# A change to a kernel

A Trainium2 kernel in Tile for eight cores. Each change is traced through the code before it is run; then its result is given, and at the end why.

## The inputs

From the reference program:

~~~python
kernel_name = 'mk_seq_postln_d1_jaxref_r8_83b021'
~~~

The reference program's inputs, by name, type and shape, before any split over the cores:

~~~text
L0_attn_embeddings: bfloat16 [8, 512, 128]
L0_attn_W_Q: bfloat16 [128, 128]
L0_attn_W_K: bfloat16 [128, 128]
L0_attn_W_V: bfloat16 [128, 128]
L0_ffn_gate_w: bfloat16 [128, 8]
L0_ffn_gate_b: bfloat16 [8]
L0_ffn_w1: bfloat16 [8, 128, 512]
L0_ffn_b1: bfloat16 [8, 512]
L0_ffn_w2: bfloat16 [8, 512, 128]
L0_ffn_b2: bfloat16 [8, 128]
L0_ffn_ln_g: bfloat16 [128]
L0_ffn_ln_b: bfloat16 [128]
~~~

## The kernel

This version passes the check below.

~~~python
import concourse.bass as bass
import concourse.tile as tile
from concourse import mybir
from concourse.libnrt import (
    PhysicalAddress,
    get_dma_mask_from_physical,
    logical_to_physical_core_id,
)
F32 = mybir.dt.float32
BF16 = mybir.dt.bfloat16
ALU = mybir.AluOpType
ACT = mybir.ActivationFunctionType
AX = mybir.AxisListType
ET = mybir.EngineType
NEG = -1.0e30
EPS = 1e-5
TEMP = 0.9
def input_shard_spec():
    return {"L0_attn_embeddings": (("core_a", "core_b", "hbm"), None, None)}
def _bcast(ap, parts):
    a = ap.unsqueeze(0)
    return a.broadcast_to([parts, *a.shape[1:]])
def kernel(tc, ins, outs):
    nc = tc.nc
    V, S, T, G = nc.vector, nc.scalar, nc.tensor, nc.gpsimd
    emb = ins["L0_attn_embeddings"]
    out = outs[0]
    scale = 1.0 / float(128.0) ** 0.5
    with (
        tc.sbuf_pool(name="const", bufs=1) as cp,
        tc.sbuf_pool(name="work", bufs=4) as wk,
        tc.sbuf_pool(name="hid", bufs=6) as hp,
        tc.psum_pool(name="ps", bufs=1) as ps,
    ):
        uid = [0]
        def bank(n):
            uid[0] += 1
            return ps.tile([128, 512], F32, name=f"b{uid[0]}", offset=2048 * n)
        def bankh(n):
            uid[0] += 1
            return ps.tile([128, 1024], BF16, name=f"b{uid[0]}", offset=2048 * n)
        def big(n):
            uid[0] += 1
            return ps.tile([128, 2, 512], F32, name=f"b{uid[0]}", offset=4096 * n)
        x_sb = cp.tile([128, 4, 128], BF16, name="x_sb")
        wq = cp.tile([128, 128], BF16, name="wq")
        wk_ = cp.tile([128, 128], BF16, name="wk")
        wva = cp.tile([128, 144], BF16, name="wva")
        gw = cp.tile([128, 8], BF16, name="gw")
        gb = cp.tile([128, 8], BF16, name="gb")
        w1 = cp.tile([128, 8, 512], BF16, name="w1")
        w1p = cp.tile([128, 8, 512], BF16, name="w1p")
        w2 = cp.tile([128, 8, 4, 128], BF16, name="w2")
        b2 = cp.tile([16, 2, 128], BF16, name="b2")
        lng = cp.tile([128, 128], BF16, name="lng")
        lnb = cp.tile([128, 128], BF16, name="lnb")
        w1d = ins["L0_ffn_w1"]
        w2d = ins["L0_ffn_w2"]
        def load_w1(es):
            nc.sync.dma_start(out=w1[:, es], in_=w1d[es].rearrange("e d f -> d e f"))
        def load_w2(es):
            nc.sync.dma_start(out=w2[:, es], in_=w2d[es].rearrange("e (p q) d -> p e q d", q=4))
        V.memset(b2[:], 0.0)
        nc.sync.dma_start(out=x_sb[:], in_=emb[0].rearrange("(c p) d -> p c d", p=128))
        nc.sync.dma_start(out=wq[:], in_=ins["L0_attn_W_Q"][:, :])
        nc.sync.dma_start(out=wk_[:], in_=ins["L0_attn_W_K"][:, :])
        nc.sync.dma_start(out=wva[:, 0:128], in_=ins["L0_attn_W_V"][:, :])
        nc.sync.dma_start(out=gw[:], in_=ins["L0_ffn_gate_w"][:, :])
        load_w1(slice(0, 1))
        row = cp.tile([128, 7, 512], BF16, name="row")
        def load_row(es):
            nc.sync.dma_start(out=row[:, es.start - 1:es.stop - 1], in_=_bcast(w1d[es, 127, :], 128))
        for es in (slice(1, 3), slice(3, 6)):
            load_row(es)
            load_w1(es)
            if es.start == 1:
                nc.sync.dma_start(out=gb[:], in_=_bcast(ins["L0_ffn_gate_b"][:], 128))
        load_w1(slice(6, 8))
        nc.sync.dma_start(out=w1p[127:128].rearrange("o e f -> o (e f)"),
                          in_=ins["L0_ffn_b1"][:, :].rearrange("e f -> (e f)").unsqueeze(0))
        load_w2(slice(0, 2))
        load_row(slice(6, 8))
        load_w2(slice(2, 4))
        load_w2(slice(4, 8))
        for k in range(2):
            nc.sync.dma_start(out=b2[8 * k:8 * k + 8, k], in_=ins["L0_ffn_b2"][:, :])
        nc.sync.dma_start(out=lnb[:], in_=_bcast(ins["L0_ffn_ln_b"][:], 128))
        nc.sync.dma_start(out=lng[:], in_=_bcast(ins["L0_ffn_ln_g"][:], 128))
        gath = [cp.tile([128, 7, 128], BF16, name=f"gath{c}") for c in range(4)]
        groups = [list(range(8))]
        with (
            tc.collective(replica_groups=groups, shared_outs=[g[:] for g in gath], sems=4) as cc,
            tc.manual_schedule(engines={ET.PE, ET.Activation, ET.DVE, ET.Pool}),
        ):
            recv = cc.sems
            negones = cp.tile([128, 128], BF16, name="negones")
            V.memset(negones[:], -1.0)
            ident = cp.tile([128, 128], BF16, name="ident")
            V.memset(ident[:], 0.0)
            dummy = cp.tile([128, 1], F32, name="dummy")
            V.memset(dummy[:], 0.0)
            S.activation(dummy[:], dummy[:], ACT.Exp)
            G.affine_select(out=ident[:], in_=ident[:], compare_op=ALU.not_equal, fill=1.0,
                            base=0, pattern=[[-1, 128]], channel_multiplier=1)
            wide = negones[:].unsqueeze(1).broadcast_to([128, 2, 128])
            wt = bank(7)
            def warm(k):
                for _ in range(k):
                    T.matmul(wt[:, 0:256].rearrange("p (a b) -> p a b", b=128), negones[:], wide)
            warm(10)
            maskq = cp.tile([128, 128], BF16, name="maskq")
            V.memset(maskq[:], 0.0)
            G.affine_select(out=maskq[:], in_=maskq[:], compare_op=ALU.is_ge, fill=NEG,
                            base=0, pattern=[[-1, 128]], channel_multiplier=1)
            maskk = cp.tile([128, 128], BF16, name="maskk")
            V.memset(maskk[:], 0.0)
            G.affine_select(out=maskk[:], in_=maskk[:], compare_op=ALU.is_ge, fill=NEG,
                            base=0, pattern=[[1, 128]], channel_multiplier=-1)
            a0 = cp.tile([128, 128], BF16, name="a0")
            G.affine_select(out=a0[:], in_=ident[:], compare_op=ALU.not_equal, fill=-1.0,
                            base=-127, pattern=[[0, 128]], channel_multiplier=1)
            ones = cp.tile([128, 128], BF16, name="ones")
            V.memset(ones[:], 1.0)
            mhalf = cp.tile([128, 1], F32, name="mhalf")
            V.memset(mhalf[:], -0.5)
            va = cp.tile([128, 4, 137], BF16, name="va")
            V.memset(va[:, :, 136:137], 1.0)
            x1b = cp.tile([128, 4, 128], BF16, name="x1b")
            V.memset(x1b[:, :, 127:128], 1.0)
            tieb = cp.tile([128, 8], F32, name="tieb")
            for e in range(8):
                V.memset(tieb[:, e:e + 1], -1e-6 * e)
            xt = cp.tile([128, 512], BF16, name="xt")
            qt = cp.tile([128, 512], BF16, name="qt")
            kt = cp.tile([128, 512], BF16, name="kt")
            for a in range(2):
                xt_ps = bankh(a)
                hs = slice(a * 256, a * 256 + 256)
                for b in range(2):
                    T.transpose(xt_ps[:, b * 128:(b + 1) * 128], x_sb[:, 2 * a + b, :], ident[:])
                (V.tensor_copy if a == 0 else S.copy)(xt[:, hs], xt_ps[:, 0:256])
            warm(2)
            for a in range(2):
                hs = slice(a * 256, a * 256 + 256)
                q_ps = bank(2 + 2 * a)
                T.matmul(q_ps[:, 0:256], wq[:], xt[:, hs])
                S.copy(qt[:, hs], q_ps[:, 0:256])
                k_ps = bank(3 + 2 * a)
                T.matmul(k_ps[:, 0:256], wk_[:], xt[:, hs])
                V.tensor_copy(kt[:, hs], k_ps[:, 0:256])
            xe = cp.tile([128, 4, 136], F32, name="xe")
            G.tensor_copy(xe[:, :, 0:128], x_sb[:])
            sp = [None] * 4
            m = [wk.tile([128, 1], F32, name="m") for _ in range(4)]
            dg = [wk.tile([128, 128], BF16, name="dg") for _ in range(4)]
            pt = [wk.tile([128, 512], BF16, name="pt") for _ in range(4)]
            def qi(i):
                return qt[:, i * 128:(i + 1) * 128]
            def s_mm(i):
                n = (i + 1) * 128
                T.matmul(sp[i][0], qi(i), kt[:, 0:n], start=True, stop=False)
                T.matmul(sp[i][0][:, n - 128:n], ident[:], maskq[:], start=False, stop=True)
            def s_max(i):
                V.reduce_max(m[i][:], sp[i][0], axis=AX.X)
                V.tensor_scalar(dg[i][:], ident[:], m[i][:], None, ALU.mult)
            def st_mm(i):
                st = sp[i][1]
                for j in range(i + 1):
                    sj = st[:, j * 128:(j + 1) * 128]
                    T.matmul(sj, kt[:, j * 128:(j + 1) * 128], qi(i), start=True, stop=False)
                    if j == i:
                        T.matmul(sj, ident[:], maskk[:], start=False, stop=False)
                    T.matmul(sj, negones[:], dg[i][:], start=False, stop=True)
            def exps(i):
                S.activation(pt[i][:, 0:(i + 1) * 128], sp[i][1], ACT.Exp, scale=scale)
            def prep(e, wp):
                T.matmul(wp, a0[:], w1[:, e, :])
            def prep_out(e, wp):
                S.copy(w1p[0:127, e, :], wp[0:127])
            w1q = w1p[:].rearrange("d e (p q) -> d e q p", q=4)
            def s_bank(n, i):
                return bank(n)[:, 0:(i + 1) * 128]
            def prep1(e, n):
                wp = bank(n)
                prep(e, wp[:])
                prep_out(e, wp[:])
            wvt_ps = bankh(6)
            T.transpose(wvt_ps[:, 0:128], wva[:, 0:128], ident[:])
            wvt = cp.tile([128, 128], BF16, name="wvt")
            S.copy(wvt[:], wvt_ps[:, 0:128])
            G.tensor_copy(wva[:, 136:144], gw[:])
            sp[0] = (s_bank(0, 0), s_bank(4, 0))
            sp[1] = (s_bank(1, 1), s_bank(5, 1))
            s_mm(0)
            s_max(0)
            s_mm(1)
            s_max(1)
            sm_ps = bank(6)
            T.matmul(sm_ps[:, 0:8], wvt[:], gw[:])
            T.matmul(sm_ps[:, 8:16], ones[:], gw[:])
            S.copy(wva[:, 128:136], sm_ps[:, 0:8])
            csgb = cp.tile([128, 16], F32, name="csgb")
            S.copy(csgb[:, 0:8], sm_ps[:, 8:16])
            def sub(e):
                G.tensor_tensor(w1p[0:127, e, :], w1[0:127, e, :], row[0:127, e - 1, :], ALU.subtract)
            sub(1)
            sub(2)
            G.tensor_tensor(csgb[:, 8:16], gb[:], tieb[:], ALU.add)
            prep1(0, 7)
            sp[2] = (s_bank(2, 2), s_bank(0, 2))
            s_mm(2)
            s_max(2)
            st_mm(0)
            exps(0)
            def vproj(a):
                v_ps = bank(6 + a)
                for b in range(2):
                    c = 2 * a + b
                    T.matmul(v_ps[:, b * 144:b * 144 + 144], xt[:, c * 128:(c + 1) * 128], wva[:])
                v3 = v_ps[:, 0:288].rearrange("p (b n) -> p b n", b=2)
                S.copy(va[:, 2 * a:2 * a + 2, 0:136], v3[:, :, 0:136])
                S.copy(xe[:, 2 * a:2 * a + 2, 128:136], v3[:, :, 136:144])
            vproj(0)
            st_mm(1)
            exps(1)
            sp[3] = (s_bank(3, 3), s_bank(1, 3))
            s_mm(3)
            y = cp.tile([128, 4, 136], F32, name="y")
            mv = cp.tile([128, 4, 2], F32, name="mv")
            rstd = cp.tile([128, 4], F32, name="rstd")
            x1T = cp.tile([128, 4, 128], BF16, name="x1T")
            logit = cp.tile([128, 4, 8], F32, name="logit")
            m8 = cp.tile([128, 4, 8], F32, name="m8")
            p = cp.tile([128, 4, 8], F32, name="p")
            acc = cp.tile([128, 4, 128], F32, name="acc")
            xb = cp.tile([128, 4, 128], F32, name="xb")
            op = [None] * 4
            def pv(i, n):
                op[i] = bank(n)
                for j in range(i + 1):
                    T.matmul(op[i][:, 0:137], pt[i][:, j * 128:(j + 1) * 128], va[:, j, :],
                             start=(j == 0), stop=(j == i))
            def ln1(i):
                V.scalar_tensor_tensor(y[:, i, :], xe[:, i, :], op[i][:, 136:137], op[i][:, 0:136],
                                       ALU.mult, ALU.add)
                er2 = wk.tile([128, 1], F32, name="er2")
                V.tensor_scalar(er2[:], op[i][:, 136:137], EPS, op[i][:, 136:137], ALU.mult, ALU.mult)
                yield
                bs = wk.tile([128, 6], F32, name="bs")
                V.bn_stats(bs[:], y[:, i, 0:128])
                yield
                V.bn_aggr(mv[:, i, :], bs[:])
                yield
                ve = wk.tile([128, 1], F32, name="ve")
                V.tensor_scalar(ve[:], mv[:, i, 1:2], er2[:], None, ALU.add)
                G.tensor_tensor(rstd[:, i:i + 1], ve[:], mhalf[:], ALU.pow)
                yield
                V.tensor_scalar(x1b[:, i, 0:127], y[:, i, 0:127], mv[:, i, 0:1], rstd[:, i:i + 1],
                                ALU.subtract, ALU.mult)
                yield
            def x1t_mm(i, n, copy):
                tp = bankh(n)
                T.transpose(tp[:, 0:128], x1b[:, i, :], ident[:])
                copy(x1T[:, i, :], tp[:, 0:128])
            def gate(a, n0, n1):
                t2 = slice(2 * a, 2 * a + 2)
                sh = [128, 2, 8]
                cs = csgb[:, 0:8].unsqueeze(1).broadcast_to(sh)
                gbb = csgb[:, 8:16].unsqueeze(1).broadcast_to(sh)
                lg = logit[:, t2, :]
                V.tensor_tensor(lg, cs, mv[:, t2, 0:1].broadcast_to(sh), ALU.mult)
                yield
                V.tensor_tensor(lg, y[:, t2, 128:136], lg, ALU.subtract)
                yield
                V.tensor_tensor(lg, lg, rstd[:, t2].unsqueeze(2).broadcast_to(sh), ALU.mult)
                yield
                V.tensor_tensor(lg, lg, gbb, ALU.add)
                yield
                for i in (2 * a, 2 * a + 1):
                    V.max(m8[:, i, :], logit[:, i, :])
                yield
                nb = wk.tile([128, 2], F32, name="nb")
                V.tensor_tensor(nb[:], m8[:, t2, 0], m8[:, t2, 1], ALU.add)
                kp = wk.tile(sh, F32, name="kp")
                V.tensor_tensor(kp[:], lg, m8[:, t2, 1:2].broadcast_to(sh), ALU.is_ge)
                yield
                z = wk.tile(sh, F32, name="z")
                V.scalar_tensor_tensor(z[:], lg, 2.0, nb[:].unsqueeze(2).broadcast_to(sh), ALU.mult, ALU.subtract)
                th = wk.tile(sh, F32, name="th")
                S.activation(th[:], z[:], ACT.Tanh, scale=0.5 / TEMP)
                yield
                V.tensor_scalar(th[:], th[:], 0.5, 0.5, ALU.mult, ALU.add)
                yield
                V.tensor_tensor(p[:, t2, :], kp[:], th[:], ALU.mult)
                pb = wk.tile([128, 16], BF16, name="pb")
                V.tensor_tensor(pb[:].rearrange("p (a e) -> p a e", a=2), kp[:], th[:], ALU.mult)
                yield
                tp = bankh(n0)
                T.transpose(tp[0:16, 0:128], pb[:], ident[:])
                pT = wk.tile([16, 128], BF16, name="pT")
                (V.tensor_copy if a == 0 else S.copy)(pT[:], tp[0:16, 0:128])
                yield
                bp = bank(n1)
                T.matmul(bp[:, 0:256], pT[:], b2[:].rearrange("k a d -> k (a d)"))
                bpv = bp[:, 0:256].rearrange("p (a d) -> p a d", a=2)
                if a == 0:
                    V.tensor_tensor(acc[:, t2, :], bpv, acc[:, t2, :], ALU.add)
                else:
                    S.copy(acc[:, t2, :], bpv)
                yield
            def resid(i):
                G.tensor_scalar(xb[:, i, :], y[:, i, 0:128], mv[:, i, 0:1], rstd[:, i:i + 1], ALU.subtract, ALU.mult)
                G.tensor_tensor(xb[:, i, :], xb[:, i, :], lnb[:], ALU.add)
            w1q = w1p[:].rearrange("d e (p q) -> d e q p", q=4)
            hps, hsb = {}, {}
            def ffn1(i, a, n):
                for b in range(2):
                    h_ps = bank(2 * n + b)
                    for f in range(4):
                        T.matmul(h_ps[:, f * 128:(f + 1) * 128], w1q[:, 2 * a + b, f, :], x1T[:, i, :])
                    h = hp.tile([128, 512], BF16, name="h")
                    S.activation(h[:], h_ps[:], ACT.Gelu)
                    hsb[i, a, b] = h
            yb = {}
            def ffn2(i, a, n, n2=None):
                y_ps = bank(n)
                yb[i, a] = ys = [y_ps[:, 0:128], y_ps[:, 128:256] if n2 is None else bank(n2)[:, 0:128]]
                for b in range(2):
                    e = 2 * a + b
                    h = hsb[i, a, b]
                    for f in range(4):
                        T.matmul(ys[b], h[:, f * 128:(f + 1) * 128], w2[:, e, f, :],
                                 start=(f == 0), stop=(f == 3))
            def combine(i, a, g=None):
                for b in range(2):
                    e = 2 * a + b
                    if e == 0 and i < 2:
                        V.tensor_scalar(acc[:, i, :], yb[i, a][b], p[:, i, e:e + 1], None, ALU.mult)
                    else:
                        V.scalar_tensor_tensor(acc[:, i, :], yb[i, a][b], p[:, i, e:e + 1],
                                               acc[:, i, :], ALU.mult, ALU.add)
                    if b == 0 and g is not None:
                        go(g)
            epst = cp.tile([128, 1], F32, name="epst")
            V.memset(epst[:], EPS)
            def moments(src):
                bs = wk.tile([128, 6], F32, name="bs")
                V.bn_stats(bs[:], src)
                yield
                mv2 = wk.tile([128, 2], F32, name="mv2")
                V.bn_aggr(mv2[:], bs[:])
                yield
                return mv2
            def rsqrt(mv2):
                ve = wk.tile([128, 1], F32, name="ve")
                G.tensor_scalar(ve[:], mv2[:, 1:2], EPS, None, ALU.add)
                rs2 = wk.tile([128, 1], F32, name="rs2")
                G.tensor_tensor(rs2[:], ve[:], mhalf[:], ALU.pow)
                return rs2
            def finish(i):
                t = wk.tile([128, 128], F32, name="t")
                u = wk.tile([128, 128], F32, name="u")
                res = wk.tile([128, 128], BF16, name="res")
                if i < 3:
                    mv2 = yield from moments(acc[:, i, :])
                    rs2 = rsqrt(mv2)
                    V.scalar_tensor_tensor(u[:], acc[:, i, :], mv2[:, 0:1], lng[:], ALU.subtract, ALU.mult)
                    yield
                    V.scalar_tensor_tensor(t[:], u[:], rs2[:], xb[:, i, :], ALU.mult, ALU.add)
                    yield
                    mv3 = yield from moments(t[:])
                    rs3 = rsqrt(mv3)
                    yield
                    (G if i == 2 else V).tensor_scalar(res[:], t[:], mv3[:, 0:1], rs3[:], ALU.subtract, ALU.mult)
                else:
                    mv2 = yield from moments(acc[:, i, :])
                    sg = wk.tile([128, 1], F32, name="sg")
                    S.activation(sg[:], mv2[:, 1:2], ACT.Sqrt, bias=epst[:])
                    V.scalar_tensor_tensor(u[:], acc[:, i, :], mv2[:, 0:1], lng[:], ALU.subtract, ALU.mult)
                    e2 = wk.tile([128, 1], F32, name="e2")
                    V.tensor_scalar(e2[:], mv2[:, 1:2], EPS, EPS, ALU.add, ALU.mult)
                    V.scalar_tensor_tensor(t[:], xb[:, i, :], sg[:], u[:], ALU.mult, ALU.add)
                    mv3 = yield from moments(t[:])
                    sg3 = wk.tile([128, 1], F32, name="sg3")
                    S.activation(sg3[:], mv3[:, 1:2], ACT.Sqrt, bias=e2[:])
                    rs3 = wk.tile([128, 1], F32, name="rs3")
                    V.reciprocal(rs3[:], sg3[:])
                    V.tensor_scalar(res[:], t[:], mv3[:, 0:1], rs3[:], ALU.subtract, ALU.mult)
                ts = slice(i * 128, (i + 1) * 128)
                for arm in tc.SwitchCoreId([ET.Pool, ET.SP], n=256):
                    rank = arm.logical % 8
                    base = arm.logical - rank
                    if rank:
                        dst = logical_to_physical_core_id(base, arm.node_id_4)
                        pa = PhysicalAddress.from_phys(dst, node_id=arm.node_id_4)
                        cc.remote_dma(
                            gath[i][:, rank - 1], res[:], remote_sem=recv[i], pid=pa.pnc, routing_id=pa.rid,
                            dma_engine_mask=get_dma_mask_from_physical(arm.pa.phys, dst),
                        )
                    else:
                        cc.wait_entry_barrier(synchronizes=[gath[i][:]])
                        nc.sync.dma_start(out=out[0, ts], in_=res[:])
                        inc = sum(
                            get_dma_mask_from_physical(
                                logical_to_physical_core_id(base + k, arm.node_id_4), arm.pa.phys
                            ).bit_count()
                            for k in range(1, 8)
                        )
                        cc.wait_inc(recv[i], inc, acquire=[gath[i][:]])
                        nc.sync.dma_start(out=out[1:8, ts].rearrange("r p d -> p r d"), in_=gath[i][:])
                yield
            def run(*gens):
                live = list(gens)
                while live:
                    for g in list(live):
                        if next(g, g) is g:
                            live.remove(g)
            def some(queue, k):
                while queue and k:
                    if next(queue[0], queue) is queue:
                        queue.pop(0)
                    else:
                        k -= 1
            L = [ln1(i) for i in range(4)]
            def go(g, k=1):
                for _ in range(k):
                    next(g, None)
            vproj(1)
            pv(0, 6)
            st_mm(2)
            exps(2)
            s_max(3)
            pv(1, 7)
            st_mm(3)
            exps(3)
            S.activation(dummy[:], dummy[:], ACT.Gelu)
            go(L[0], 3)
            go(L[1])
            go(L[0])
            go(L[1], 3)
            go(L[0])
            pv(2, 4)
            pv(3, 5)
            go(L[2])
            x1t_mm(0, 2, V.tensor_copy)
            ffn1(0, 0, 0)
            go(L[1])
            for e in range(3, 6):
                sub(e)
            g0, g1 = gate(0, 4, 4), gate(1, 4, 4)
            go(g0)
            go(L[2])
            go(g0)
            go(L[2])
            x1t_mm(1, 3, V.tensor_copy)
            ffn1(1, 0, 1)
            go(g0)
            go(L[3])
            go(g0, 2)
            go(L[2])
            go(g0)
            go(L[3])
            ffn1(0, 1, 0)
            go(g0)
            go(L[3], 2)
            sub(6)
            sub(7)
            ffn2(0, 0, 5)
            go(g0, 2)
            combine(0, 0)
            go(L[2])
            ffn1(1, 1, 1)
            ffn2(1, 0, 6)
            go(g0)
            combine(1, 0)
            go(L[3])
            ffn1(0, 2, 0)
            ffn2(0, 1, 7)
            go(g0)
            x1t_mm(2, 4, V.tensor_copy)
            go(g1)
            combine(0, 1, g1)
            ffn1(1, 2, 1)
            ffn2(1, 1, 5)
            go(g1)
            x1t_mm(3, 4, V.tensor_copy)
            combine(1, 1, g1)
            ffn1(0, 3, 0)
            ffn2(0, 2, 6)
            go(g1)
            combine(0, 2, g1)
            go(g1)
            ffn1(1, 3, 1)
            ffn2(1, 2, 7)
            go(g1)
            combine(1, 2, g1)
            for i in range(4):
                resid(i)
            F = [finish(i) for i in range(4)]
            ffn1(2, 0, 0)
            ffn2(0, 3, 5)
            go(g1)
            combine(0, 3)
            ffn1(2, 1, 1)
            ffn2(1, 3, 6)
            go(g1)
            go(F[0])
            combine(1, 3, F[0])
            ffn1(2, 2, 0)
            ffn2(2, 0, 7)
            go(F[0])
            go(F[1])
            combine(2, 0, F[1])
            ffn1(2, 3, 1)
            ffn2(2, 1, 5)
            go(F[0])
            go(F[1])
            combine(2, 1, F[0])
            ffn1(3, 0, 0)
            ffn2(2, 2, 6)
            go(F[0])
            go(F[1])
            combine(2, 2, F[1])
            go(F[0])
            ffn1(3, 1, 1)
            ffn2(2, 3, 7)
            go(F[1], 2)
            combine(2, 3, F[0])
            ffn1(3, 2, 0)
            ffn2(3, 0, 5)
            go(F[2])
            combine(3, 0, F[2])
            go(F[2])
            ffn1(3, 3, 1)
            S.activation(dummy[:], dummy[:], ACT.Sqrt)
            ffn2(3, 1, 6)
            go(F[1])
            combine(3, 1, F[2])
            ffn2(3, 2, 7)
            go(F[2])
            combine(3, 2, F[2])
            go(F[2])
            ffn2(3, 3, 5, 4)
            combine(3, 3, F[2])
            go(F[3], 20)
~~~

## The check

Each version is built for the chip and then run in the instruction-level simulator with its race detector on. The run must end, and the outputs must be finite and agree with the reference within bounds. A version can fail by a data race, a semaphore race, a deadlock, NaN or inf, wrong values, a read of memory that it has not written, or a refusal by the build. The simulator fills memory that was never written with NaN and refuses most reads of bytes that still belong to an earlier tile. Tile gives a tile its slot at its first write; tiles of one tag take their slots in the order in which the code first writes them, while other ready work may be reordered; a deadlock over slots is found when the kernel is built.

## Change 1, to the kernel above

~~~diff
--- before.py
+++ after.py
@@ -104,7 +104,7 @@
                             base=0, pattern=[[-1, 128]], channel_multiplier=1)
             wide = negones[:].unsqueeze(1).broadcast_to([128, 2, 128])
             wt = bank(7)
-            def warm(k):
+            def warm(k, wt=wt):
                 for _ in range(k):
                     T.matmul(wt[:, 0:256].rearrange("p (a b) -> p a b", b=128), negones[:], wide)
             warm(10)
@@ -286,6 +286,8 @@
                 yield
                 z = wk.tile(sh, F32, name="z")
                 V.scalar_tensor_tensor(z[:], lg, 2.0, nb[:].unsqueeze(2).broadcast_to(sh), ALU.mult, ALU.subtract)
+                if a:
+                    yield
                 th = wk.tile(sh, F32, name="th")
                 S.activation(th[:], z[:], ACT.Tanh, scale=0.5 / TEMP)
                 yield
@@ -371,7 +373,7 @@
                     mv3 = yield from moments(t[:])
                     rs3 = rsqrt(mv3)
                     yield
-                    (G if i == 2 else V).tensor_scalar(res[:], t[:], mv3[:, 0:1], rs3[:], ALU.subtract, ALU.mult)
+                    (V if i == 0 else G).tensor_scalar(res[:], t[:], mv3[:, 0:1], rs3[:], ALU.subtract, ALU.mult)
                 else:
                     mv2 = yield from moments(acc[:, i, :])
                     sg = wk.tile([128, 1], F32, name="sg")
@@ -441,6 +443,7 @@
             go(L[0])
             pv(2, 4)
             pv(3, 5)
+            warm(4, bank(1))
             go(L[2])
             x1t_mm(0, 2, V.tensor_copy)
             ffn1(0, 0, 0)
@@ -468,28 +471,25 @@
             ffn2(0, 0, 5)
             go(g0, 2)
             combine(0, 0)
-            go(L[2])
             ffn1(1, 1, 1)
             ffn2(1, 0, 6)
-            go(g0)
+            go(L[2])
             combine(1, 0)
-            go(L[3])
             ffn1(0, 2, 0)
             ffn2(0, 1, 7)
-            go(g0)
+            go(L[3])
+            combine(0, 1)
             x1t_mm(2, 4, V.tensor_copy)
             go(g1)
-            combine(0, 1, g1)
             ffn1(1, 2, 1)
             ffn2(1, 1, 5)
-            go(g1)
+            combine(1, 1, g1)
             x1t_mm(3, 4, V.tensor_copy)
-            combine(1, 1, g1)
             ffn1(0, 3, 0)
             ffn2(0, 2, 6)
             go(g1)
             combine(0, 2, g1)
-            go(g1)
+            go(g0)
             ffn1(1, 3, 1)
             ffn2(1, 2, 7)
             go(g1)
@@ -497,17 +497,21 @@
             for i in range(4):
                 resid(i)
             F = [finish(i) for i in range(4)]
+            go(g1)
             ffn1(2, 0, 0)
             ffn2(0, 3, 5)
-            go(g1)
-            combine(0, 3)
+            go(g0)
+            go(g1)
+            combine(0, 3, g1)
             ffn1(2, 1, 1)
             ffn2(1, 3, 6)
-            go(g1)
             go(F[0])
+            go(g1)
             combine(1, 3, F[0])
             ffn1(2, 2, 0)
+            go(g1)
             ffn2(2, 0, 7)
+            go(g1)
             go(F[0])
             go(F[1])
             combine(2, 0, F[1])
@@ -535,11 +539,12 @@
             S.activation(dummy[:], dummy[:], ACT.Sqrt)
             ffn2(3, 1, 6)
             go(F[1])
-            combine(3, 1, F[2])
+            combine(3, 1)
             ffn2(3, 2, 7)
-            go(F[2])
             combine(3, 2, F[2])
-            go(F[2])
             ffn2(3, 3, 5, 4)
             combine(3, 3, F[2])
+            go(F[2], 2)
+            go(F[3], 2)
+            go(F[2], 9)
             go(F[3], 20)
~~~

### Trace

1. The hunks, in order.
 - `warm` takes the tile as `wt=wt`; the default is the bank 7 tile.
 - `gate` gets one more `yield` when `a` is 1, between the write of `z` and the Tanh.
 - `finish`: `res` of i = 1 moves from V to G; i = 0 stays on V, i = 2 on G.
 - `warm(4, bank(1))` is added after `pv(3, 5)`: PSUM bank 1, columns 0:256.
 - The middle of the schedule moves stages of `L[2]`, `L[3]`, `g0`, `g1` (`x1b`, `acc`, `pT`, bank 4).
 - Around `F` creation, `g0` and `g1` stages are placed later.
 - The tail moves stages of `F[2]` and `F[3]` (tags `bs`, `mv2`, `ve`, `rs2`, `t`, `u`, `res`).

2. Is `wt` bound when `def warm(k, wt=wt)` is evaluated? `wt = bank(7)` stands on the line above, so `warm(10)` and `warm(2)` still write bank 7. The new call passes a fresh tile with the same slice and the same operands, `negones` and `wide`, both written long before.

3. Does the bank 1 tile overrun live data? Earlier tenants are `xt_ps` for a = 1, `sp[1][0]` and `sp[3][1]`. The last is written by `st_mm(3)` and last read by `exps(3)`. `pv(3, 5)`, just before on PE, already needs `pt[3]` from that same `exps(3)`, so the new wait is on something PE has had to wait for anyway, and no cycle arises. The Trainium skill's PSUM page forbids two engines in one bank and quadrant at once; the ACT read is complete before these matmuls start. The next tenant is `ffn1(0, 0, 0)` with b = 1, also a PE write, and the same page says PSUM writes land in issue order. Nobody reads the warm tile, so partial coverage of 256 columns exposes nothing: `ffn1` writes all 512 columns before Gelu reads them.

4. Count the `ln1` stages (1 `y`, 2 `bn_stats`, 3 `bn_aggr`, 4 `rstd`, 5 `x1b`). `L[2]` has had four calls before `ffn1(0, 1, 0)`; `L[3]` has had 1, 1 and then 2 = four by `sub(6)`. The fifth call of `L[2]` is now after `ffn2(1, 0, 6)`, that of `L[3]` after `ffn2(0, 1, 7)`. `x1t_mm(2, 4, ...)` and `x1t_mm(3, 4, ...)` both follow. So `x1b[:, 2]` and `x1b[:, 3]` are written before the transposes, and `x1T` before `ffn1(2, 0, 0)`.

5. Count `g0` (11 stages: 9 writes `p` and `pb`, 10 `pT`, 11 `acc`). Calls 1 to 7 stand before `sub(6)`; `go(g0, 2)` gives 8 and 9. Hence `p` exists at `combine(0, 0)`. Stage 10 is now after `combine(0, 2, g1)`, stage 11 after `ffn2(0, 3, 5)`. Stage 11 does `acc = bpv + acc` on tokens 0 and 1. Could it read unwritten `acc`, or be wiped by an assignment? The assignments with e = 0 are in `combine(0, 0)` and `combine(1, 0)`, both far earlier, and every later combine adds. `F[0]` starts after `combine(0, 3, g1)`, so the bias is included. The sum only changes its fp32 order.

6. Count `g1`, now 12 stages: 7 `z`, 8 Tanh, 9 affine, 10 `p`/`pb`, 11 `pT`, 12 `acc` copy. Calls: 1 after `x1t_mm(2)`; 2 in `combine(1, 1, g1)`; 3 after `ffn2(0, 2, 6)`; 4 in `combine(0, 2, g1)`; 5 after `ffn2(1, 2, 7)`; 6 in `combine(1, 2, g1)`; 7 after `F = [...]`; 8 after `go(g0)`; 9 in `combine(0, 3, g1)`; 10 after `go(F[0])`; 11 after `ffn1(2, 2, 0)`; 12 after `ffn2(2, 0, 7)`. Then `combine(2, 0, F[1])` reads `p[:, 2]` and `acc[:, 2]`. Exactly twelve, with none missing. Stage 1 reads `mv` and `rstd` is read in stage 3; both `L[2]` and `L[3]` passed stage 4 earlier.

7. Bank 4 in the new order: `x1t` of 2, `x1t` of 3, `tp` of g0, `bp` of g0, `tp` of g1, `bp` of g1, then `bank(n2)` in `ffn2(3, 3, 5, 4)`. Each tile is read by the copy or add in its own stage before the next tile is written. Earlier, `op[2]` in bank 4 is consumed by stage 1 of `L[2]`. No tile is read after its successor.

8. Does an in-order cycle arise among PE, ACT and V? In g0 stage 10 PE transposes `pb`, long since written; V copies. In stage 11 PE needs that copy; V then adds. For g1, Tanh sits on ACT behind the Gelus of `ffn1(2, 0, 0)`, whose matmuls precede on PE, and needs `z`, issued on V after `combine(1, 2)`. Stage 9 on V needs Tanh. Stage 11: PE waits for `pb`, which V issues before `combine(1, 3, F[0])`; its predecessor `combine(0, 3)` needs only `ffn2(0, 3, 5)`, earlier on PE. ACT's `pT` copy follows the Gelus of `ffn1(2, 2, 0)`, also earlier on PE. Every wait points backwards in the printed order.

9. Do the y banks 5, 6 and 7 and the `h` slots hold? The order of `ffn1` and `ffn2` calls is unchanged, so `h` with six slots sees the same sequence. Each combine still stands before its bank returns; for instance `combine(0, 1)` reads bank 7 before `ffn2(1, 2, 7)`.

10. Count `finish` (1 stats, 2 aggr, 3 `rs2`/`u`, 4 `t`, 5 stats, 6 aggr, 7 `rs3`, 8 `res` and send). `F[0]` and `F[1]` keep their eight. `F[2]`: 1 after `combine(2, 3)`, 2 in `combine(3, 0)`, 3, then 4 in `combine(3, 2)`, 5 in `combine(3, 3)`, `go(F[2], 2)` gives 6 and 7, and the 8th is the first of `go(F[2], 9)`. `next(g, None)` makes surplus calls harmless. `F[3]` stage 1 follows `combine(3, 3)`, so `acc[:, 3]` is complete. The sends remain in the order 0, 1, 2, 3.

11. Slots with four buffers. `mv2` writes: F0, F1, F0, F1, F2, F2, F3, F3. The 7th (`F[3]` stage 2) reuses the 3rd, last read at `F[0]` stage 8 in `combine(2, 3, F[0])`; when the 8th is written the slots of the 4th, last read at `F[1]` stage 8, and of the 5th, last read at `F[2]` stage 3, are both free. The 6th, still awaited by `F[2]` stage 8, is in a different slot from both. `bs` number 11 reuses number 7, consumed by `F[0]` stage 6. `rs2` number 6 reuses number 2, read at `F[1]` stage 4. `ve` number 10 reuses number 6, read by the pow beside it. `t`, `u` and `res` have four tiles each; the gate tags have two. No write precedes the last read of its slot's former tile.

12. Is G legal for `res` of i = 1? All operands, `t`, `mv3` and `rs3`, are in SBUF, and `res` is an SBUF tile; no PSUM is touched. `rs3` is written by Pool and read there as a tracked tile, so Tile orders the read behind the write. The send reads `res` as a tracked tile.

13. Weighing: the riskiest new access is g0 stage 11 on `acc`, closed by its place before `combine(0, 3, g1)` and after the assigning combines; next is the interleaving of `F[2]` and `F[3]`, closed by the slot counts. No fault was found; the forecast is a pass, with residual doubt in the cross-core arms.

Verdict before the run: it passes the check (chance of passing: 92 in 100).

### Result

The version passed the check.

## Why change 1 passed

A near version read memory that it had not written, or went out of bounds:

~~~text
concourse.bass_interp.WorkerFailure: Worker process crashed during simulation: 1 (exit code 1), 2 (exit code 1), 3 (exit code 1), 4 (exit code 1), 5 (exit code 1), 6 (exit code 1), 7 (exit code 1), 8 (exit code 1)
Worker 1 raised RuntimeError: Attempt to read data for sbuf tensor acc_302 (id: 59) accessed memory that's uninitialized
(The other workers' errors are in this exception's `raised`, and on stderr.)
~~~

From that version to this one:

~~~diff
--- before.py
+++ after.py
@@ -510,4 +510,5 @@
             combine(1, 3, F[0])
             ffn1(2, 2, 0)
+            go(g1)
             ffn2(2, 0, 7)
             go(g1)
~~~

The tight place is the stage count of `g1`. The added `if a:` / `yield` splits the stage that wrote `z` and ran the Tanh, so `gate(1, 4, 4)` now has 12 stages instead of 11, and only the last holds `S.copy(acc[:, t2, :], bpv)`. That copy is the first write of `acc[:, 2:4]`.

The first reader is `combine(2, 0, F[1])`. Because `e == 0 and i < 2` is false for i = 2, it takes the branch that adds `acc[:, i, :]`, so it reads the old value.

Recounted, `g1` is advanced 12 times before that point:
- calls 1 to 6 run up to `combine(1, 2, g1)`;
- call 7 follows `F = [...]`;
- call 8 follows `go(g0)`;
- call 9 is in `combine(0, 3, g1)`;
- call 10 follows `go(F[0])`;
- call 11 follows `ffn1(2, 2, 0)`;
- call 12 follows `ffn2(2, 0, 7)`.

The near version lacks the `go(g1)` after `ffn1(2, 2, 0)`, so its last call stops at stage 11, the `pT` copy, and the bias copy is never issued. Its message says `acc_302` was read uninitialized. It does not name the instruction; `combine(2, 0, F[1])` is the likely one, being the first read of anything in `acc[:, 2:4]`.

The rule comes from the code: a generator's work is issued only when `next` reaches it. The message shows the result. The passing run settles nothing about the chip.

The trace in hindsight. The forecast was right. Step 6 decided it: twelve stages, twelve calls, the last before `combine(2, 0, F[1])`; the near version has eleven.

Step 8 is false in "its predecessor `combine(0, 3)` needs only `ffn2(0, 3, 5)`". On V, the `bn_stats` of `F[0]` stands between that combine and the write of `pb`, and the combine also reads `p` and `acc`, the latter after `g0`'s stage 11. The order still points backwards, so the conclusion stands.

Step 13 ranked `g0`'s stage 11 riskiest, while the near run broke at `g1`'s stage 12, which step 6 had closed. The result settles, for the simulator, the doubt about the cross-core arms.

To carry over. When a `yield` is added to a generator that is advanced by hand, recount its stages against the `go` calls and the calls inside `combine` up to the first reader of what its last stage writes.
